# Layer-0 edge phase: new completion accounting for the wide-group fallback gather, with a running count table built in setup

A Trainium2 kernel in raw Bass, reviewed for correctness before it was run.

## The reference

~~~python
import numpy as np
import jax
import jax.numpy as jnp
def _softmax(x, axis=-1):
    return jax.nn.softmax(x, axis=axis)
def _gelu(x):
    return jax.nn.gelu(x, approximate=True)
def _silu(x):
    return jax.nn.silu(x)
def _sigmoid(x):
    return jax.nn.sigmoid(x)
def _layernorm(x, axis=-1, eps=1e-05):
    m = jnp.mean(x, axis=axis, keepdims=True)
    v = jnp.var(x, axis=axis, keepdims=True)
    return (x - m) / jnp.sqrt(v + eps)
def _scatter_add(tgt, idx, src, axis=0):
    return tgt.at[idx].add(src)
def _segment_sum(src, seg, n):
    return jax.ops.segment_sum(src, seg, n)
kernel_name = 'mk_gnn_resnorm_d2_gnn_r32_78d33a'
def setup_inputs(seed: int=0):
    np.random.seed(seed)
    _w = jnp.asarray
    def _rec_inputs():
        import jax
        import jax.numpy as jnp
        _gk = jax.random.key(seed)
        x = -0.000202 + 1 * jax.random.normal(jax.random.fold_in(_gk, 1), (50000, 128), jnp.float32)
        src = jax.random.randint(jax.random.fold_in(_gk, 2), (50000,), 0, 50000, jnp.int32)
        dst = jax.random.randint(jax.random.fold_in(_gk, 3), (50000,), 0, 50000, jnp.int32)
        _o = jnp.argsort(dst, stable=True)
        src = src[_o]
        dst = dst[_o]
        edge_attr_2 = 0.000452788 + 0.999756 * jax.random.normal(jax.random.fold_in(_gk, 11), (50000, 2), jnp.float32)
        return (x, src, dst, edge_attr_2)
    x, src, dst, edge_attr_2 = _rec_inputs()
    def _L0_gnn_setup():
        import jax, jax.numpy as jnp
        import numpy as np
        N, E, D, H, O = (50000, 25000, 128, 128, 128)
        BN_EPS = 1e-05
        key = jax.random.key(seed)
        ks = jax.random.split(key, 6)
        x = jax.random.normal(ks[0], (N, D), dtype=jnp.float32)
        edge_index = jax.random.randint(ks[1], (2, E), 0, N, dtype=jnp.int64)
        W_msg = jax.random.normal(ks[2], (2 * D, H), dtype=jnp.float32) * (1.0 / np.sqrt(2 * D))
        b_msg = jnp.zeros((H,), dtype=jnp.float32)
        W_upd = jax.random.normal(ks[3], (D + H, O), dtype=jnp.float32) * (1.0 / np.sqrt(D + H))
        b_upd = jnp.zeros((O,), dtype=jnp.float32)
        prelu_a = jnp.full((1,), 0.25, dtype=jnp.float32)
        gamma = jnp.ones((O,), dtype=jnp.float32)
        beta = jnp.zeros((O,), dtype=jnp.float32)
        return {'x': x, 'edge_index': edge_index, 'W_msg': W_msg, 'b_msg': b_msg, 'W_upd': W_upd, 'b_upd': b_upd, 'prelu_a': prelu_a, 'gamma': gamma, 'beta': beta}
    _L0_gnn_all = _L0_gnn_setup()
    _L0_gnn_in = {k: v for k, v in _L0_gnn_all.items() if k in ('W_msg', 'b_msg', 'W_upd', 'b_upd', 'prelu_a', 'gamma', 'beta')}
    del _L0_gnn_all
    def _L1_gnn_setup():
        import jax, jax.numpy as jnp
        import numpy as np
        N, IN_DIM, HID, OUT_DIM, H, EDGE_DIM, E = (50000, 128, 128, 128, 4, 2, 25000)
        C = HID // H
        NEG_SLOPE = 0.2
        def _gatv2_encoder(x, edge_index, edge_attr, w_in, b_in, w_l, b_l, w_r, b_r, w_e, att, bias_conv, w_out, b_out):
            n = x.shape[0]
            h = jax.nn.elu(x @ w_in + b_in)
            x_l = (h @ w_l + b_l).reshape(n, H, C)
            x_r = (h @ w_r + b_r).reshape(n, H, C)
            loop = jnp.arange(n)
            src = jnp.concatenate([edge_index[0], loop])
            dst = jnp.concatenate([edge_index[1], loop])
            ea = jnp.concatenate([edge_attr, jnp.broadcast_to(edge_attr.mean(0), (n, edge_attr.shape[1]))], axis=0)
            e_feat = (ea @ w_e).reshape(-1, H, C)
            z = jax.nn.leaky_relu(x_l[src] + x_r[dst] + e_feat, NEG_SLOPE)
            alpha = jnp.einsum('ehc,hc->eh', z, att)
            m = jax.ops.segment_max(alpha, dst, num_segments=n)
            ex = jnp.exp(alpha - m[dst])
            s = jax.ops.segment_sum(ex, dst, num_segments=n)
            a = ex / s[dst]
            msg = x_l[src] * a[:, :, None]
            agg = jax.ops.segment_sum(msg, dst, num_segments=n).reshape(n, H * C)
            h2 = jax.nn.elu(agg + bias_conv)
            return h2 @ w_out + b_out
        key = jax.random.key(seed)
        ks = jax.random.split(key, 16)
        s_in = 1.0 / np.sqrt(IN_DIM)
        s_h = 1.0 / np.sqrt(HID)
        s_e = 1.0 / np.sqrt(EDGE_DIM)
        return {'x': jax.random.normal(ks[0], (N, IN_DIM), jnp.float32), 'edge_index': jax.random.randint(ks[1], (2, E), 0, N, jnp.int64), 'edge_attr': jax.random.normal(ks[2], (E, EDGE_DIM), jnp.float32), 'w_in': jax.random.normal(ks[3], (IN_DIM, HID), jnp.float32) * s_in, 'b_in': jnp.zeros((HID,), jnp.float32), 'w_l': jax.random.normal(ks[4], (HID, H * C), jnp.float32) * s_h, 'b_l': jnp.zeros((H * C,), jnp.float32), 'w_r': jax.random.normal(ks[5], (HID, H * C), jnp.float32) * s_h, 'b_r': jnp.zeros((H * C,), jnp.float32), 'w_e': jax.random.normal(ks[6], (EDGE_DIM, H * C), jnp.float32) * s_e, 'att': jax.random.normal(ks[7], (H, C), jnp.float32) * (1.0 / np.sqrt(C)), 'bias_conv': jnp.zeros((H * C,), jnp.float32), 'w_out': jax.random.normal(ks[8], (HID, OUT_DIM), jnp.float32) * s_h, 'b_out': jnp.zeros((OUT_DIM,), jnp.float32)}
    _L1_gnn_all = _L1_gnn_setup()
    _L1_gnn_in = {k: v for k, v in _L1_gnn_all.items() if k in ('w_in', 'b_in', 'w_l', 'b_l', 'w_r', 'b_r', 'w_e', 'att', 'bias_conv', 'w_out', 'b_out')}
    del _L1_gnn_all
    return {'x': x, 'src': src, 'dst': dst, 'edge_attr_2': edge_attr_2, 'L0_gnn_W_msg': _L0_gnn_in['W_msg'], 'L0_gnn_b_msg': _L0_gnn_in['b_msg'], 'L0_gnn_W_upd': _L0_gnn_in['W_upd'], 'L0_gnn_b_upd': _L0_gnn_in['b_upd'], 'L0_gnn_prelu_a': _L0_gnn_in['prelu_a'], 'L0_gnn_gamma': _L0_gnn_in['gamma'], 'L0_gnn_beta': _L0_gnn_in['beta'], 'L1_gnn_w_in': _L1_gnn_in['w_in'], 'L1_gnn_b_in': _L1_gnn_in['b_in'], 'L1_gnn_w_l': _L1_gnn_in['w_l'], 'L1_gnn_b_l': _L1_gnn_in['b_l'], 'L1_gnn_w_r': _L1_gnn_in['w_r'], 'L1_gnn_b_r': _L1_gnn_in['b_r'], 'L1_gnn_w_e': _L1_gnn_in['w_e'], 'L1_gnn_att': _L1_gnn_in['att'], 'L1_gnn_bias_conv': _L1_gnn_in['bias_conv'], 'L1_gnn_w_out': _L1_gnn_in['w_out'], 'L1_gnn_b_out': _L1_gnn_in['b_out']}
def reference(x, src, dst, edge_attr_2, L0_gnn_W_msg, L0_gnn_b_msg, L0_gnn_W_upd, L0_gnn_b_upd, L0_gnn_prelu_a, L0_gnn_gamma, L0_gnn_beta, L1_gnn_w_in, L1_gnn_b_in, L1_gnn_w_l, L1_gnn_b_l, L1_gnn_w_r, L1_gnn_b_r, L1_gnn_w_e, L1_gnn_att, L1_gnn_bias_conv, L1_gnn_w_out, L1_gnn_b_out):
    import jax
    import jax.numpy as jnp
    def _L0_gnn_ref(x, edge_index, W_msg, b_msg, W_upd, b_upd, prelu_a, gamma, beta):
        import jax, jax.numpy as jnp
        import numpy as np
        N, E, D, H, O = (50000, 25000, 128, 128, 128)
        BN_EPS = 1e-05
        src, dst = (edge_index[0], edge_index[1])
        n = x.shape[0]
        msg_in = jnp.concatenate([x[src], x[dst]], axis=-1)
        m = jax.nn.relu(msg_in @ W_msg + b_msg)
        agg = jax.ops.segment_sum(m, dst, num_segments=n)
        cnt = jax.ops.segment_sum(jnp.ones((m.shape[0],), m.dtype), dst, num_segments=n)
        agg = agg / jnp.maximum(cnt, 1.0)[:, None]
        h = jnp.concatenate([x, agg], axis=-1) @ W_upd + b_upd
        h = jnp.where(h >= 0, h, prelu_a[0] * h)
        mean = jnp.mean(h, axis=0)
        var = jnp.mean(jnp.square(h - mean), axis=0)
        out = (h - mean) * jax.lax.rsqrt(var + BN_EPS) * gamma + beta
        return out
    def _L1_gnn_ref(x, edge_index, edge_attr, w_in, b_in, w_l, b_l, w_r, b_r, w_e, att, bias_conv, w_out, b_out):
        import jax, jax.numpy as jnp
        import numpy as np
        N, IN_DIM, HID, OUT_DIM, H, EDGE_DIM, E = (50000, 128, 128, 128, 4, 2, 25000)
        C = HID // H
        NEG_SLOPE = 0.2
        def _gatv2_encoder(x, edge_index, edge_attr, w_in, b_in, w_l, b_l, w_r, b_r, w_e, att, bias_conv, w_out, b_out):
            n = x.shape[0]
            h = jax.nn.elu(x @ w_in + b_in)
            x_l = (h @ w_l + b_l).reshape(n, H, C)
            x_r = (h @ w_r + b_r).reshape(n, H, C)
            loop = jnp.arange(n)
            src = jnp.concatenate([edge_index[0], loop])
            dst = jnp.concatenate([edge_index[1], loop])
            ea = jnp.concatenate([edge_attr, jnp.broadcast_to(edge_attr.mean(0), (n, edge_attr.shape[1]))], axis=0)
            e_feat = (ea @ w_e).reshape(-1, H, C)
            z = jax.nn.leaky_relu(x_l[src] + x_r[dst] + e_feat, NEG_SLOPE)
            alpha = jnp.einsum('ehc,hc->eh', z, att)
            m = jax.ops.segment_max(alpha, dst, num_segments=n)
            ex = jnp.exp(alpha - m[dst])
            s = jax.ops.segment_sum(ex, dst, num_segments=n)
            a = ex / s[dst]
            msg = x_l[src] * a[:, :, None]
            agg = jax.ops.segment_sum(msg, dst, num_segments=n).reshape(n, H * C)
            h2 = jax.nn.elu(agg + bias_conv)
            return h2 @ w_out + b_out
        return _gatv2_encoder(x, edge_index, edge_attr, w_in, b_in, w_l, b_l, w_r, b_r, w_e, att, bias_conv, w_out, b_out)
    edge_index = jnp.stack([src, dst])
    x = _layernorm(x + _L0_gnn_ref(x, edge_index, L0_gnn_W_msg, L0_gnn_b_msg, L0_gnn_W_upd, L0_gnn_b_upd, L0_gnn_prelu_a, L0_gnn_gamma, L0_gnn_beta), axis=-1)
    x = _layernorm(x + _L1_gnn_ref(x, edge_index, edge_attr_2, L1_gnn_w_in, L1_gnn_b_in, L1_gnn_w_l, L1_gnn_b_l, L1_gnn_w_r, L1_gnn_b_r, L1_gnn_w_e, L1_gnn_att, L1_gnn_bias_conv, L1_gnn_w_out, L1_gnn_b_out), axis=-1)
    return x
_drawn_inputs = setup_inputs
def setup_inputs(seed=0):
    import zlib
    import numpy as np
    out = dict(_drawn_inputs(seed))
    spreads = {'L0_gnn_b_msg': (0.0, 0.1),
     'L0_gnn_b_upd': (0.0, 0.1),
     'L0_gnn_gamma': (1.0, 0.2),
     'L0_gnn_beta': (0.0, 0.1),
     'L1_gnn_b_in': (0.0, 0.1),
     'L1_gnn_b_l': (0.0, 0.1),
     'L1_gnn_b_r': (0.0, 0.8),
     'L1_gnn_bias_conv': (0.0, 0.1),
     'L1_gnn_b_out': (0.0, 0.1)}
    factors = {}
    for name, (base, spread) in spreads.items():
        noise = np.random.default_rng([zlib.crc32(name.encode()), seed]).standard_normal(out[name].shape)
        drawn = base * np.exp(spread * noise) if base else spread * noise
        out[name] = jnp.asarray(drawn.astype(out[name].dtype))
    for name, factor in factors.items():
        out[name] = (out[name] * factor).astype(out[name].dtype)
    return out
~~~

## The kernel before

This version passed the check below.

Parts that the change does not touch are left out, as marked.

~~~python
from contextlib import ExitStack
import concourse.bass as bass
from concourse import mybir
from concourse.alu_op_type import AluOpType as ALU
P = 128
D = 128
HEADS, C = 4, 32
TILES = 4
G = P * TILES
ROW3 = D + HEADS
ROWA = ROW3 + HEADS
BIG = 1.0e30
SKIP = 1 << 20
EPS = 1.0e-5
SLOPE = 0.2
LN_LINKS = 13
WINDOW = 2 * P
HALVES = WINDOW // P
PARTS = 3
PAIRS = PARTS * PARTS
F32, I32, BF16 = mybir.dt.float32, mybir.dt.int32, mybir.dt.bfloat16
ACT = mybir.ActivationFunctionType
AX = mybir.AxisListType
def group_rows(table, g, width):
    return table[bass.ds(g * G, G), 0:width].rearrange("(p k) w -> p k w", k=TILES)
def slots(first, count):
    return first * count
def need(eng, sem, value, gate=None):
    if isinstance(value, int) and value <= 0:
        return
    eng.wait_ge(sem, value)
    if gate is not None:
        eng.sem_inc(gate, 1)
def run_stages(eng, stages, groups):
    def step(i, u, least, most):
# ... lines 36 to 40 left out
    for g in range(2 * first):
        step(g // 2, g % 2, 0, g)
    with eng.Fori(first, groups // 2) as i:
        for u in range(2):
            step(i, u, 0, deepest)
    for g in range(groups, groups + deepest):
        step(g // 2, g % 2, g - groups + 1, deepest)
def run_groups(eng, body, groups):
    for u in range(2):
        body(0, u)
    with eng.Fori(1, groups // 2) as i:
        for u in range(2):
            body(i, u)
def inv_sqrt_steps(nc, y, v, t):
    newton = [lambda: nc.vector.scalar_tensor_tensor(t, y, -0.5, y, ALU.mult, ALU.mult),
              lambda: nc.vector.tensor_tensor(t, t, v, ALU.mult),
              lambda: nc.vector.scalar_tensor_tensor(y, t, 1.5, y, ALU.add, ALU.mult)]
    return [lambda: nc.vector.tensor_scalar(v, v, EPS, None, ALU.add),
            lambda: nc.vector.tensor_scalar(t.bitcast(I32), v.bitcast(I32), 1, None, ALU.logical_shift_right),
            lambda: nc.vector.tensor_scalar(y.bitcast(I32), t.bitcast(I32), -1.0, float(0x5F3759DF), ALU.mult, ALU.add),
            *newton, *newton, *newton]
def load_windows(sp, i, u, table, windows, bases, loaded):
    for k in range(TILES):
        base = sp.value_load(bases[0:1, bass.ds((i * 2 + u) * TILES + k, 1)], min_val=0, max_val=table.shape[0] - WINDOW)
        sp.dma_start(windows[u][:, k, :, :], table[bass.ds(base, WINDOW), 0:D].rearrange("(w p) d -> p w d", p=P)
                     ).then_inc(loaded[u], 16)
def gather_wide(pool, gate, i, u, table, windows, rows, wide, loaded, fixed):
    is_wide = pool.value_load(wide[0:1, bass.ds(i * 2 + u, 1)], min_val=0, max_val=1)
    with pool.If(is_wide):
        need(pool, loaded[u], (i + 1) * (16 * TILES), gate)
        for k in range(TILES):
            pool.indirect_dma_start(
                out=windows[u][:, k, 0, :], out_offset=None, in_=table,
                in_offset=bass.IndirectOffsetOnAxis(ap=rows[u][:, 1, k:k + 1], axis=0)).then_inc(fixed[u], 16)
    with pool.Else():
        pool.sem_inc(fixed[u], 16 * TILES)
def norm_stages(nc, dve, gate, src, src_ready, stats, mv, tiny, stat_sb, mv_sb, step, used, done):
    def stat(k):
        def stage(i, u):
            g = i * 2 + u
            if k == 0:
                dve.wait_ge(src_ready, g + 1)
                need(dve, mv_sb, g)
                dve.sem_inc(gate, 1)
            last = nc.vector.bn_stats(stats[:, k, :], src[u][:, k, :])
            if k == TILES - 1:
                last.then_inc(stat_sb, 1)
        return stage
    def aggregate(i, u):
        g = i * 2 + u
        dve.wait_ge(stat_sb, g + 1)
        need(dve, done, g - 1)
        dve.sem_inc(gate, 1)
        for k in range(TILES):
            last = nc.vector.bn_aggr(mv[u][:, k, :], stats[:, k, :])
        last.then_inc(mv_sb, 1)
    def link(n):
        def stage(i, u):
# ... lines 99 to 108 left out
            else:
                nc.vector.scalar_tensor_tensor(shift, mv[u][:, :, 0], -1.0, y, ALU.mult, ALU.mult).then_inc(done, 1)
        return stage
    return [stat(k) for k in range(TILES)], aggregate, [link(n) for n in range(LN_LINKS)]
def build(nc, x, src_col, dst_col, next_col, dst_row, next_row, prev_row, before_row, ea_row,
          W_msg, b_msg, W_upd, b_upd, prelu_a, gamma, beta,
          w_in, b_in, w_l, b_l, w_r, b_r, w_e, att, bias_conv, w_out, b_out, out, n_nodes, n_edges):
    NP = x.shape[0]
    GROUPS = NP // G
    EG = dst_row.shape[0]
    ET = EG * TILES
    VALID = n_nodes - (GROUPS - 1) * G
    assert GROUPS == EG and EG % 2 == 0 and VALID % TILES == 0 and VALID > 0
    HALF = GROUPS // 2
    EHALF = EG // 2
    def scratch(name, shape):
        return nc.dram_tensor(name, shape, F32, kind="Internal").ap()
    sums0 = scratch("sums0", (NP, D))
    h_t = scratch("h_t", (D, NP))
    x1_t = scratch("x1", (NP, D))
    xl_t = scratch("xl", (NP, ROW3))
    xr_t = scratch("xr", (NP, D))
    sums1 = scratch("sums1", (NP, ROWA))
    positions = scratch("positions", (EG, G))
    bases_t = nc.dram_tensor("bases_t", (EG, TILES), I32, kind="Internal").ap()
    wide_t = nc.dram_tensor("wide_t", (EG, 1), I32, kind="Internal").ap()
    masks = scratch("masks", (EG, 3, G))
    ea_parts = nc.dram_tensor("ea_parts", (EG, PAIRS * 2, G), BF16, kind="Internal").ap()
    we_parts = nc.dram_tensor("we_parts", (3, 2, D), BF16, kind="Internal").ap()
    top = ExitStack()
    with top:
        def sb(name, shape, dt=F32, ctx=top):
            return ctx.enter_context(nc.sbuf_tensor(name, shape, dt))
        def pb(name, shape=(P, G), ctx=top):
            return ctx.enter_context(nc.psum_tensor(name, list(shape), F32))
        def sem(name):
            return top.enter_context(nc.semaphore(name))
        def sem2(name):
            return [sem(f"{name}{u}") for u in range(2)]
        ident = sb("ident", [P, P])
# ... lines 149 to 155 left out
        we = sb("we", [2, D])
        we18 = sb("we18", [PAIRS * 2, D], BF16)
        attb = sb("attb", [P, HEADS])
        cols = sb("cols", [P, 12])
# ... lines 160 to 162 left out
        bout = sb("bout", [P, D])
        srcc = sb("srcc", [P, ET], I32)
        dstc = sb("dstc", [P, ET], I32)
        nextc = sb("nextc", [P, ET], I32)
        dstf = sb("dstf", [P, ET])
        idx = sb("idx", [P, EG, 3, TILES], I32)
        bn = sb("bn", [P, GROUPS - 1 + TILES, 6])
        bnmv = sb("bnmv", [P, 2])
        lane = sb("lane", [P, HALVES])
        bases = sb("bases", [1, EG * TILES], I32)
        wide = sb("wide", [1, EG], I32)
        blank = sb("blank", [P, TILES, ROWA])
        cleared0, cleared1 = sem("cleared0"), sem("cleared1")
        gate = sem("gate")
        with ExitStack() as ctx:
            rows = sb("rows", [EG, 4, G], I32, ctx)
            rowf = sb("rowf", [EG, 4, G], F32, ctx)
            lanes, lanef = sb("lanes", [EG, G], I32, ctx), sb("lanef", [EG, G], F32, ctx)
            lanec = sb("lanec", [P, HALVES], I32, ctx)
            base, widef = sb("base", [EG, TILES], F32, ctx), sb("widef", [EG, 1], F32, ctx)
            basei, widei = sb("basei", [EG, TILES], I32, ctx), sb("widei", [EG, 1], I32, ctx)
            pos = sb("pos", [EG, G], F32, ctx)
            befo = sb("befo", [EG, 1], I32, ctx)
            befof = sb("befof", [EG, 1], F32, ctx)
            mask = sb("mask", [EG, 3, G], F32, ctx)
            keep = sb("keep", [P, ET], F32, ctx)
            eag = sb("eag", [EG, 2, G], F32, ctx)
            eas = sb("eas", [EG, 2], F32, ctx)
            emean = sb("emean", [2, 1], F32, ctx)
            eap = sb("eap", [EG, PARTS, 2, G], BF16, ctx)
            earest = sb("earest", [EG, 2, G], F32, ctx)
            wep = sb("wep", [2, PARTS, D], BF16, ctx)
            werest = sb("werest", [2, D], F32, ctx)
            ps = pb("ps_setup", ctx=ctx)
            loaded = sem("loaded")
            zeros, made = sem("zeros"), sem("made")
            tables_ready = sem("tables_ready")
            mean_sb, mean_ps = sem("mean_sb"), sem("mean_ps")
            att0, att_in = sem("att0"), sem("att_in")
            pst = sem("pstep_setup")
            written, again_in = sem("written"), sem("again_in")
            n_loads = 17 + 10
            block = ctx.enter_context(nc.Block())
            @block.sync
            def _(sp):
                def load(dst, src):
                    sp.dma_start(dst, src).then_inc(loaded, 16)
                load(srcc[:, :], src_col)
                load(dstc[:, :], dst_col)
                load(nextc[:, :], next_col)
                load(rows[:, 0, :], dst_row)
                load(rows[:, 1, :], next_row)
                load(rows[:, 2, :], prev_row)
                load(befo[:, :], before_row)
                load(eag[:, :, :], ea_row)
                for j in range(2):
                    load(wm[:, j, :], W_msg[j * D:(j + 1) * D, :])
                    load(wu[:, j, :], W_upd[j * D:(j + 1) * D, :])
                load(win[:, :], w_in)
                load(wlr[:, 0, :], w_l)
                load(wlr[:, 1, :], w_r)
                load(wout[:, :], w_out)
                load(we[:, :], w_e)
                sp.wait_ge(tables_ready, 1)
                sp.dma_start(positions, pos[:, :]).then_inc(written, 16)
                sp.dma_start(bases_t, basei[:, :]).then_inc(written, 16)
                sp.dma_start(wide_t, widei[:, :]).then_inc(written, 16)
                sp.wait_ge(tables_ready, 2)
                sp.dma_start(masks, mask[:, :, :]).then_inc(written, 16)
                sp.wait_ge(tables_ready, 3)
                for j in range(PARTS):
                    sp.dma_start(ea_parts[:, j * 2 * PARTS:(j + 1) * 2 * PARTS, :].rearrange("g (a d) q -> g a d q", a=PARTS),
                                 eap[:, :, :, :]).then_inc(written, 16)
                sp.dma_start(we_parts.rearrange("a d f -> d a f"), wep[:, :, :]).then_inc(written, 16)
                sp.wait_ge(written, 16 * (4 + PARTS + 1))
                for j in range(PARTS):
                    for a in range(PARTS):
                        row = (j * PARTS + a) * 2
                        sp.dma_start(we18[row:row + 2, :], we_parts[j, :, :]).then_inc(again_in, 16)
                sp.dma_start(bases[:, :], bases_t.rearrange("g k -> (g k)").rearrange("(o q) -> o q", o=1)).then_inc(again_in, 16)
                sp.dma_start(wide[:, :], wide_t.rearrange("g o -> o g")).then_inc(again_in, 16)
                sp.wait_ge(again_in, 16 * (PAIRS + 2))
            @block.scalar
            def _(act):
                for col, vec in ((bmsg, b_msg), (bupd, b_upd), (gam, gamma), (bet, beta), (bin_, b_in), (bl, b_l),
                                 (br, b_r), (bconv, bias_conv)):
                    act.dma_start(col, vec.rearrange("(p o) -> p o", o=1)).then_inc(loaded, 16)
                act.dma_start(alpha, prelu_a.partition_broadcast(P)).then_inc(loaded, 16)
                act.dma_start(bout[:, :], b_out.partition_broadcast(P)).then_inc(loaded, 16)
                act.wait_ge(att0, 1)
                for h in range(HEADS):
                    act.dma_start(attb[h * C:(h + 1) * C, h:h + 1], att[h:h + 1, :].rearrange("o c -> c o")).then_inc(att_in, 16)
                act.wait_ge(att_in, 16 * HEADS)
                act.wait_ge(zeros, 1)
                with act.Fori(0, GROUPS) as g:
                    act.dma_start(group_rows(sums0, g, D), blank[:, :, 0:D]).then_inc(cleared0, 16)
            @block.gpsimd
# ... lines 260 to 275 left out
            def _(dve):
# ... lines 277 to 284 left out
                nc.vector.memset(attb[:, :], 0.0).then_inc(att0, 1)
                dve.wait_ge(loaded, 16 * n_loads)
                chain(nc.vector.tensor_copy(dstf[:, :], dstc[:, :]))
                chain(nc.vector.tensor_tensor(keep[:, :], dstc[:, :], nextc[:, :], ALU.is_equal))
                by_group = "p (g k) -> p g k"
                chain(nc.vector.scalar_tensor_tensor(idx[:, :, 2, :], keep[:, :].rearrange(by_group, k=TILES), float(SKIP),
                                                     dstf[:, :].rearrange(by_group, k=TILES), ALU.mult, ALU.add))
                chain(nc.vector.tensor_copy(idx[:, :, 0, :], srcc[:, :].rearrange(by_group, k=TILES)))
                chain(nc.vector.tensor_copy(idx[:, :, 1, :], dstc[:, :].rearrange(by_group, k=TILES)))
                chain(nc.vector.tensor_copy(befof[:, :], befo[:, :]))
                chain(nc.vector.tensor_copy(rowf[:, 0:3, :], rows[:, 0:3, :]))
                tiles = "g (k p) -> g k p"
                chain(nc.vector.tensor_scalar(base[:, :], rowf[:, 0, :].rearrange(tiles, p=P)[:, :, P - 1], float(NP - WINDOW), None,
                                              ALU.min))
                chain(nc.vector.tensor_tensor(pos[:, :].rearrange(tiles, p=P), rowf[:, 0, :].rearrange(tiles, p=P),
                                              base[:, :].unsqueeze(2).broadcast_to([EG, TILES, P]), ALU.subtract))
                chain(nc.vector.tensor_reduce(widef[:, :], pos[:, :].rearrange(tiles, p=P)[:, :, 0], AX.X, ALU.max))
                chain(nc.vector.tensor_scalar(widef[:, :], widef[:, :], float(WINDOW - 1), None, ALU.is_gt))
                dve.wait_ge(made, 4)
                chain(nc.vector.tensor_copy(lanef[:, :], lanes[:, :]))
                chain(nc.vector.tensor_copy(lane[:, :], lanec[:, :]))
                chain(nc.vector.tensor_tensor(lanef[:, :], lanef[:, :], pos[:, :], ALU.subtract))
                chain(nc.vector.scalar_tensor_tensor(pos[:, :], lanef[:, :], widef[:, 0:1], pos[:, :], ALU.mult, ALU.add))
                chain(nc.vector.tensor_copy(basei[:, :], base[:, :]))
                chain(nc.vector.tensor_copy(widei[:, :], widef[:, :]))
                dve.sem_inc(tables_ready, 1)
                chain(nc.vector.tensor_tensor(mask[:, 0, :], rowf[:, 0, :], rowf[:, 2, :], ALU.not_equal))
                chain(nc.vector.tensor_tensor(mask[:, 1, :], rowf[:, 0, :], rowf[:, 1, :], ALU.not_equal))
                chain(nc.vector.memset(mask[:, 1, :].rearrange("g (k p) -> g k p", p=P)[:, :, 0:1], 1.0))
                chain(nc.vector.tensor_scalar(mask[:, 0:2, :], mask[:, 0:2, :], -BIG, None, ALU.mult))
                for k in range(TILES - 1):
                    nc.vector.tensor_scalar(mask[:, 2, k * P:(k + 1) * P], rowf[:, 0, k * P:(k + 1) * P],
                                            rowf[:, 0, (k + 1) * P:(k + 1) * P + 1], None, ALU.is_equal)
                nc.vector.tensor_scalar(mask[:, 2, (TILES - 1) * P:], rowf[:, 0, (TILES - 1) * P:], befof[:, 0:1], None,
                                        ALU.is_equal).then_inc(tables_ready, 1)
                for parts, rest, full in ((eap[:, :, :, :].rearrange("g a d q -> g a (d q)"), earest[:, :, :].rearrange("g d q -> g (d q)"),
                                           eag[:, :, :].rearrange("g d q -> g (d q)")), (wep[:, :, :], werest[:, :], we[:, :])):
# ... lines 322 to 325 left out
                    chain(nc.vector.tensor_copy(parts[:, 2, :], rest))
                dve.sem_inc(tables_ready, 1)
                chain(nc.vector.tensor_reduce(eas[:, :], eag[:, :, :], AX.X, ALU.add))
                dve.sem_inc(mean_sb, 1)
                dve.wait_ge(mean_ps, 1)
                nc.vector.tensor_scalar(emean[:, :], ps[0:2, 0:1], 1.0 / n_edges, None, ALU.mult).then_inc(mean_sb, 1)
                chain(nc.vector.tensor_tensor(bz, bl, br, ALU.add))
                chain(nc.vector.tensor_scalar(binm1, bin_, -1.0, None, ALU.add))
                chain(nc.vector.tensor_tensor(bc, bconv, bl, ALU.add))
                chain(nc.vector.tensor_scalar(bcm1, bc, -1.0, None, ALU.add))
                chain(nc.vector.tensor_tensor(wsum[:, :], wlr[:, 0, :], wlr[:, 1, :], ALU.add))
                dve.wait_ge(mean_ps, 2)
                chain(nc.vector.tensor_tensor(bself, bz, ps[:, 1:2], ALU.add))
        with ExitStack() as ctx:
            gidx = [sb(f"gidx{u}", [P, 2, TILES], I32, ctx) for u in range(2)]
            sidx = [sb(f"sidx{u}", [P, TILES], I32, ctx) for u in range(2)]
            xe = [sb(f"xe{u}", [P, TILES, D], F32, ctx) for u in range(2)]
            xw = [sb(f"xw{u}", [P, TILES, HALVES, D], F32, ctx) for u in range(2)]
            posb = [sb(f"posb{u}", [P, G], F32, ctx) for u in range(2)]
            pick = [sb(f"pick{u}", [P, HALVES, G], F32, ctx) for u in range(2)]
            drow = [sb(f"drow{u}", [P, G], I32, ctx) for u in range(2)]
            frow = [sb(f"frow{u}", [1, G], F32, ctx) for u in range(2)]
            same = [sb(f"same{u}", [P, TILES, P], F32, ctx) for u in range(2)]
            xT = [[sb(f"xT{j}{u}", [P, G], F32, ctx) for u in range(2)] for j in range(2)]
            mT = [sb(f"mT{u}", [P, G], F32, ctx) for u in range(2)]
            mu = [sb(f"mu{u}", [P, TILES, D + 1], F32, ctx) for u in range(2)]
            carry = [sb(f"carry{j}", [1, D + 1], F32, ctx) for j in range(2)]
            rcnt = sb("rcnt", [P, TILES], F32, ctx)
            osum = [sb(f"osum{u}", [P, TILES, D], F32, ctx) for u in range(2)]
            ps_x = [pb(f"ps_x{j}", ctx=ctx) for j in range(2)]
            ps_m, ps_u = pb("ps_m", ctx=ctx), pb("ps_u", ctx=ctx)
            ps_a = [pb(f"ps_a{k}", ctx=ctx) for k in range(TILES)]
            gidx_set, sidx_set, pos_in = sem("gidx_set"), sem("sidx_set"), sem2("pos_in")
            gathered, scattered, rows_in = sem2("gathered"), sem2("scattered"), sem2("rows_in")
            gathered_t = [sem2(f"xposed{j}_") for j in range(2)]
            xT_ready = [sem(f"xT_ready{j}") for j in range(2)]
            m_ps, m_sb, u_ps, u_sb = sem("m_ps"), sem("m_sb"), sem("u_ps"), sem("u_sb")
            same_ready, agg_ps, carry_ready = sem("same_ready"), sem("agg_ps"), sem("carry_ready")
            osum_ready = sem2("osum_ready")
            init = sem("init_p1")
            win_in, fixed = sem2("win_in"), sem2("fixed")
            pick_sb = sem("pick_sb")
            rc = sem("rcnt_ready")
            block = ctx.enter_context(nc.Block())
            @block.sync
            def _(sp):
                def load_windows_and_positions(i, u):
                    need(sp, gathered_t[1][u], i, gate)
                    load_windows(sp, i, u, x, xw, bases, win_in)
                    sp.dma_start(posb[u][:, :], positions[bass.ds(i * 2 + u, 1), :].rearrange("o q -> (o q)").partition_broadcast(P)
                                 ).then_inc(pos_in[u], 16)
                def load_rows(i, u):
                    g = i * 2 + u
                    need(sp, same_ready, g - 1, gate)
                    need(sp, agg_ps, (g - 1) * TILES, gate)
                    sp.dma_start(drow[u][:, :], dst_row[bass.ds(g, 1), :].rearrange("o q -> (o q)").partition_broadcast(P)
                                 ).then_inc(rows_in[u], 16)
                    sp.dma_start(frow[u][:, :], masks[bass.ds(g, 1), 2, :]).then_inc(rows_in[u], 16)
                    sp.dma_start(group_rows(sums1, g, ROWA), blank[:, :, :]).then_inc(cleared1, 16)
                run_stages(sp, [(load_windows_and_positions, 0), (load_rows, 1)], EG)
                sp.wait_ge(cleared1, 16 * EG)
            @block.gpsimd
            def _(pool):
                def hold(sem_, value):
                    need(pool, sem_, value, gate)
                def gather(i, u):
                    g = i * 2 + u
                    hold(gathered_t[0][u], i)
                    hold(gathered[u], i * (16 * TILES))
                    hold(fixed[u], i * (16 * TILES))
                    nc.gpsimd.tensor_copy(gidx[u][:, :, :], idx[:, bass.ds(g, 1), 0:2, :].rearrange("p o j k -> p (o j) k")
                                          ).then_inc(gidx_set, 1)
                    hold(gidx_set, g + 1)
                    for k in reversed(range(TILES)):
                        pool.indirect_dma_start(
                            out=xe[u][:, k, :], out_offset=None, in_=x,
                            in_offset=bass.IndirectOffsetOnAxis(ap=gidx[u][:, 0, k:k + 1], axis=0)).then_inc(gathered[u], 16)
                    gather_wide(pool, gate, i, u, x, xw, gidx, wide, win_in, fixed)
                def scatter(i, u):
                    g = i * 2 + u
                    hold(scattered[u], i * (16 * TILES))
                    nc.gpsimd.tensor_copy(sidx[u][:, :], idx[:, bass.ds(g, 1), 2, :].rearrange("p o k -> p (o k)")
                                          ).then_inc(sidx_set, 1)
                    hold(sidx_set, g + 1)
                    hold(osum_ready[u], i + 1)
                    if isinstance(i, int) and g == 0:
                        hold(cleared0, 16 * GROUPS)
                    for k in range(TILES):
                        pool.indirect_dma_start(
                            out=sums0, out_offset=bass.IndirectOffsetOnAxis(ap=sidx[u][:, k:k + 1], axis=0),
                            in_=osum[u][:, k, :], in_offset=None, bounds_check=NP - 1, oob_is_err=False).then_inc(scattered[u], 16)
                run_stages(pool, [(scatter, 4), (gather, 0)], EG)
                for u in range(2):
                    pool.wait_ge(scattered[u], 16 * TILES * EHALF)
            @block.tensor
            def _(pe):
                pe.wait_ge(init, 1)
                def turn(i, u):
                    g = i * 2 + u
                    pe.wait_ge(gathered[u], (i + 1) * (16 * TILES))
                    need(pe, xT_ready[0], g)
                    for k in range(TILES):
                        last = nc.tensor.transpose(ps_x[0][:, k * P:(k + 1) * P], xe[u][:, k, :], ident[:, :])
                    last.then_inc(gathered_t[0][u], 1)
                def pick_rows(i, u):
                    g = i * 2 + u
                    pe.wait_ge(win_in[u], (i + 1) * (16 * TILES))
                    pe.wait_ge(fixed[u], (i + 1) * (16 * TILES))
                    pe.wait_ge(pick_sb, g + 1)
                    need(pe, xT_ready[1], g)
                    for k in range(TILES):
                        for w in range(HALVES):
                            last = nc.tensor.matmul(ps_x[1][:, k * P:(k + 1) * P], xw[u][:, k, w, :], pick[u][:, w, k * P:(k + 1) * P],
                                                    start=w == 0, stop=w == HALVES - 1)
                    last.then_inc(gathered_t[1][u], 1)
                def messages(i, u):
                    g = i * 2 + u
                    pe.wait_ge(xT_ready[0], g + 1)
                    need(pe, m_sb, g)
                    nc.tensor.matmul(ps_m[:, :], wm[:, 0, :], xT[0][u][:, :], start=True, stop=False)
# ... lines 446 to 490 left out
            def _(dve):
# ... lines 492 to 496 left out
                def compare(i, u):
# ... lines 498 to 500 left out
                    nc.vector.tensor_tensor(same[u][:, :, :], drow[u][:, :].rearrange("p (k q) -> p k q", k=TILES),
                                            dstf[:, bass.ds(g * TILES, TILES)].unsqueeze(2).broadcast_to([P, TILES, P]),
                                            ALU.is_equal).then_inc(same_ready, 1)
                def choose(i, u):
# ... lines 505 to 533 left out
        with ExitStack() as ctx:
# ... lines 535 to 554 left out
            def _(pool):
                def group(i, u):
                    g = i * 2 + u
                    pool.wait_ge(h_sb, g + 1)
                    pool.sem_inc(gate, 1)
                    pool.dma_start(h_t[:, bass.ds(g * G, G)], hT[u][:, :]).then_inc(stored[u], 16)
                run_groups(pool, group, GROUPS)
                for u in range(2):
# ... lines 563 to 597 left out
            def _(dve):
                def group(i, u, valid=P):
                    g = i * 2 + u
                    dve.wait_ge(hb_sb, g + 1)
                    nc.vector.tensor_scalar(neg[:, :], hb[u][:, :], 0.0, alpha, ALU.min, ALU.mult).then_inc(neg_sb, 1)
                    dve.wait_ge(neg_sb, g + 1)
                    need(dve, stored[u], i * 16)
                    nc.vector.scalar_tensor_tensor(hT[u][:, :], hb[u][:, :], 0.0, neg[:, :], ALU.max, ALU.add).then_inc(h_sb, 1)
                    dve.wait_ge(h_sb, g + 1)
                    dve.sem_inc(gate, 1)
                    if valid == P:
                        nc.vector.bn_stats(bn[:, bass.ds(g, 1), :].rearrange("p o s -> p (o s)"), hT[u][:, :]).then_inc(stat, 1)
                    else:
                        for k in range(TILES):
# ... lines 612 to 632 left out
        with ExitStack() as ctx:
# ... lines 634 to 658 left out
            def _(sp):
                def load(i, u):
                    g = i * 2 + u
                    need(sp, yt, g - 1, gate)
                    sp.dma_start(hT[u][:, :], h_t[:, bass.ds(g * G, G)]).then_inc(h_in[u], 16)
                    need(sp, r_sb, g - 1, gate)
                    sp.dma_start(xn[u][:, :, :], group_rows(x, g, D)).then_inc(x_in[u], 16)
# ... lines 666 to 783 left out
            def _(dve):
                def linear(i, u):
                    g = i * 2 + u
                    dve.wait_ge(ex_sb, g + 1)
                    need(dve, el_sb, g)
                    nc.vector.tensor_scalar(lin[:, :], ps_h[:, :], binm1, -1.0, ALU.add, ALU.max).then_inc(lin_sb, 1)
                def elu(i, u):
                    g = i * 2 + u
                    dve.wait_ge(lin_sb, g + 1)
                    need(dve, r_ps, g - 1)
                    nc.vector.scalar_tensor_tensor(el[u][:, :], ex[u][:, :], 1.0, lin[:, :], ALU.min, ALU.add).then_inc(el_sb, 1)
                def residual(i, u):
                    g = i * 2 + u
# ... lines 797 to 799 left out
                    nc.vector.tensor_tensor(r[u][:, :, :], xn[u][:, :, :], ps_y[u][:, :].rearrange("p (k d) -> p k d", k=TILES),
                                            ALU.add).then_inc(r_sb, 1)
                def leak(i, u):
                    g = i * 2 + u
                    dve.wait_ge(zb_sb, g + 1)
                    need(dve, s_ps, g - 1)
                    nc.vector.scalar_tensor_tensor(zs[u][:, :], zb[u][:, :], SLOPE, zb[u][:, :], ALU.mult, ALU.max).then_inc(z_sb, 1)
                stat, aggregate, t = norm_stages(nc, dve, gate, r, r_sb, stats, mv, tiny, stat_sb, mv_sb, dstep, x1_sb, nrm)
                run_stages(dve, [(t[0], 2), (linear, 4), (t[1], 2), (elu, 4), (t[2], 2), (residual, 1), (t[3], 2), (stat[0], 1),
                                 (t[4], 2), (stat[1], 1), (t[5], 2), (stat[2], 1), (t[6], 2), (stat[3], 1), (t[7], 2),
                                 (leak, 5), (t[8], 2), (aggregate, 1), (t[9], 2), (t[10], 2), (t[11], 2), (t[12], 2)], GROUPS)
        with ExitStack() as ctx:
# ... lines 812 to 836 left out
            WE, WM, WC = 0, TILES * HEADS, 2 * TILES * HEADS
# ... lines 838 to 847 left out
            def _(sp):
                def group(i, u):
# ... lines 850 to 853 left out
                    sp.dma_start(drow[u][:, :], dst_row[bass.ds(g, 1), :].rearrange("o q -> (o q)").partition_broadcast(P)
                                 ).then_inc(rows_in[u], 16)
                    sp.dma_start(frow[u][:, :], masks[bass.ds(g, 1), 2, :]).then_inc(rows_in[u], 16)
                    sp.dma_start(reset[u][:, :, :], masks[bass.ds(g, 1), 0:2, :].rearrange("o j q -> (o j) q").partition_broadcast(HEADS)
                                 ).then_inc(rows_in[u], 16)
                    sp.dma_start(ea[u][:, :], ea_parts[bass.ds(g, 1), :, :].rearrange("o j q -> (o j) q")).then_inc(rows_in[u], 16)
                run_groups(sp, group, EG)
            @block.gpsimd
            def _(pool):
                def hold(sem_, value):
                    need(pool, sem_, value, gate)
                def gather(i, u):
# ... lines 866 to 871 left out
                    for table, rows, j in ((xl_t, gl, 0), (xr_t, gr, 1)):
                        for k in range(TILES):
                            pool.indirect_dma_start(
                                out=rows[u][:, k, :], out_offset=None, in_=table,
                                in_offset=bass.IndirectOffsetOnAxis(ap=gidx[u][:, j, k:k + 1], axis=0)).then_inc(gathered[u], 16)
                def scatter(i, u):
                    g = i * 2 + u
# ... lines 879 to 883 left out
                    for k in range(TILES):
                        pool.indirect_dma_start(
                            out=sums1, out_offset=bass.IndirectOffsetOnAxis(ap=sidx[u][:, k:k + 1], axis=0),
                            in_=osum[u][:, k, :], in_offset=None, bounds_check=NP - 1, oob_is_err=False).then_inc(scattered[u], 16)
                run_stages(pool, [(scatter, 3), (gather, 0)], EG)
                for u in range(2):
# ... lines 890 to 966 left out
            def _(dve):
# ... lines 968 to 972 left out
                def add_rows(i, u):
                    g = i * 2 + u
                    dve.wait_ge(gathered[u], (i + 1) * (16 * 2 * TILES))
                    need(dve, z_ps, g)
                    nc.vector.tensor_tensor(zr[:, :, :], gl[u][:, :, 0:D], gr[u][:, :, :], ALU.add).then_inc(zr_sb, 1)
                def compare(i, u):
                    g = i * 2 + u
# ... lines 980 to 984 left out
                def leak(i, u):
# ... lines 986 to 988 left out
                    need(dve, z_sb, g)
                    nc.vector.tensor_tensor(zb[:, :], eT[:, :], ps_z[:, :], ALU.add).then_inc(zb_sb, 1)
                    dve.wait_ge(zb_sb, g + 1)
                    need(dve, al_ps, g)
                    nc.vector.scalar_tensor_tensor(zT[:, :], zb[:, :], SLOPE, zb[:, :], ALU.mult, ALU.max).then_inc(z_sb, 1)
                def running_maximum(i, u):
                    g = i * 2 + u
                    dve.wait_ge(al_ps, g + 1)
                    nc.vector.tensor_tensor_scan(run[:, ::-1], reset[u][:, 0, ::-1], ps_al[0:HEADS, ::-1], mx[1 - u][:, 0:1],
                                                 ALU.add, ALU.max).then_inc(run_sb, 1)
                def maxima(i, u):
                    g = i * 2 + u
# ... lines 1001 to 1010 left out
                    dve.wait_ge(dcar_sb, g * 2 + 1)
                    nc.vector.tensor_scalar(dcar[:, :], dcar[:, :], 0.0, None, ALU.min).then_inc(dcar_sb, 1)
                def payload(i, u):
                    g = i * 2 + u
# ... lines 1015 to 1045 left out
        with ExitStack() as ctx:
# ... lines 1047 to 1089 left out
            def _(pool):
                def with_bias(i, u):
# ... lines 1092 to 1094 left out
                    nc.gpsimd.tensor_tensor(xb[u][:, :, :], x1[u][:, :, :], bout[:, :].unsqueeze(1).broadcast_to([P, TILES, D]),
                                            ALU.add).then_inc(xb_sb, 1)
                def weigh(out, rows, part):
                    def stage(i, u):
                        g = i * 2 + u
# ... lines 1100 to 1150 left out
            def _(dve):
# ... lines 1152 to 1162 left out
                def linear(i, u):
                    g = i * 2 + u
                    dve.wait_ge(ex_sb, g + 1)
                    need(dve, el_sb, g)
                    nc.vector.tensor_scalar(lin[:, :], ps_g[u][:, :], bcm1, -1.0, ALU.add, ALU.max).then_inc(lin_sb, 1)
                def elu(i, u):
                    g = i * 2 + u
                    dve.wait_ge(lin_sb, g + 1)
                    need(dve, o_ps, g - 1)
                    nc.vector.scalar_tensor_tensor(el[u][:, :], ex[u][:, :], 1.0, lin[:, :], ALU.min, ALU.add).then_inc(el_sb, 1)
                def residual(i, u):
                    g = i * 2 + u
# ... lines 1175 to 1177 left out
                    nc.vector.tensor_tensor(r[u][:, :, :], xb[u][:, :, :], ps_o[u][:, :].rearrange("p (k d) -> p k d", k=TILES),
                                            ALU.add).then_inc(r_sb, 1)
                def denominators(n):
                    def stage(i, u):
# ... lines 1182 to 1204 left out
_WEIGHTS = ["L0_gnn_W_msg", "L0_gnn_b_msg", "L0_gnn_W_upd", "L0_gnn_b_upd", "L0_gnn_prelu_a", "L0_gnn_gamma", "L0_gnn_beta",
            "L1_gnn_w_in", "L1_gnn_b_in", "L1_gnn_w_l", "L1_gnn_b_l", "L1_gnn_w_r", "L1_gnn_b_r", "L1_gnn_w_e", "L1_gnn_att",
            "L1_gnn_bias_conv", "L1_gnn_w_out", "L1_gnn_b_out"]
def kernel(**inputs):
# ... lines 1209 to 1215 left out
    n_pad, e_pad = -(-n // pair) * pair, -(-e // pair) * pair
    def rows(a):
        return np.ascontiguousarray(a.reshape(-1, G)[:, ::-1])
    def cols(a):
# ... lines 1220 to 1234 left out
    args = [nc.dram_tensor("in_" + k, a.shape, mybir.dt.from_np(a.dtype), kind="ExternalInput").ap() for k, a in arrays.items()]
    out = nc.dram_tensor("out", (n_pad, D), F32, kind="ExternalOutput").ap()
# ... lines 1237 to 1240 left out
~~~

## The change

The window path serves almost every group, so the per-parity `fixed` semaphores and their `Else` increment are replaced. Each wide group now carries a cumulative target, 64 times the number of wide groups so far. Pool waits for that target on one semaphore, `wide_in`, and then signals `whole` once per group for the tensor engine. The targets come from a prefix scan over the wide flags at the end of setup. The wide threshold drops to 140, so the fallback path really runs on these inputs.

~~~diff
--- before.py
+++ after.py
@@ -63,18 +63,18 @@
     for k in range(TILES):
         base = sp.value_load(bases[0:1, bass.ds((i * 2 + u) * TILES + k, 1)], min_val=0, max_val=table.shape[0] - WINDOW)
         sp.dma_start(windows[u][:, k, :, :], table[bass.ds(base, WINDOW), 0:D].rearrange("(w p) d -> p w d", p=P)
                      ).then_inc(loaded[u], 16)
-def gather_wide(pool, gate, i, u, table, windows, rows, wide, loaded, fixed):
-    is_wide = pool.value_load(wide[0:1, bass.ds(i * 2 + u, 1)], min_val=0, max_val=1)
-    with pool.If(is_wide):
+def gather_wide(pool, gate, i, u, table, windows, rows, wide, loaded, wide_in, whole):
+    count = pool.value_load(wide[0:1, bass.ds(i * 2 + u, 1)], min_val=0, max_val=16 * TILES * wide.shape[1])
+    with pool.If(count):
         need(pool, loaded[u], (i + 1) * (16 * TILES), gate)
         for k in range(TILES):
             pool.indirect_dma_start(
                 out=windows[u][:, k, 0, :], out_offset=None, in_=table,
-                in_offset=bass.IndirectOffsetOnAxis(ap=rows[u][:, 1, k:k + 1], axis=0)).then_inc(fixed[u], 16)
-    with pool.Else():
-        pool.sem_inc(fixed[u], 16 * TILES)
+                in_offset=bass.IndirectOffsetOnAxis(ap=rows[u][:, 1, k:k + 1], axis=0)).then_inc(wide_in, 16)
+        pool.wait_ge(wide_in, count)
+    pool.sem_inc(whole, 1)
 def norm_stages(nc, dve, gate, src, src_ready, stats, mv, tiny, stat_sb, mv_sb, step, used, done):
     def stat(k):
         def stage(i, u):
             g = i * 2 + u
@@ -130,9 +130,9 @@
     xr_t = scratch("xr", (NP, D))
     sums1 = scratch("sums1", (NP, ROWA))
     positions = scratch("positions", (EG, G))
     bases_t = nc.dram_tensor("bases_t", (EG, TILES), I32, kind="Internal").ap()
-    wide_t = nc.dram_tensor("wide_t", (EG, 1), I32, kind="Internal").ap()
+    wide_t = scratch("wide_t", (EG, 1))
     masks = scratch("masks", (EG, 3, G))
     ea_parts = nc.dram_tensor("ea_parts", (EG, PAIRS * 2, G), BF16, kind="Internal").ap()
     we_parts = nc.dram_tensor("we_parts", (3, 2, D), BF16, kind="Internal").ap()
     top = ExitStack()
@@ -179,9 +179,10 @@
             rowf = sb("rowf", [EG, 4, G], F32, ctx)
             lanes, lanef = sb("lanes", [EG, G], I32, ctx), sb("lanef", [EG, G], F32, ctx)
             lanec = sb("lanec", [P, HALVES], I32, ctx)
             base, widef = sb("base", [EG, TILES], F32, ctx), sb("widef", [EG, 1], F32, ctx)
-            basei, widei = sb("basei", [EG, TILES], I32, ctx), sb("widei", [EG, 1], I32, ctx)
+            basei, ones_row = sb("basei", [EG, TILES], I32, ctx), sb("ones_row", [1, EG], F32, ctx)
+            wide_row, wide_sum = sb("wide_row", [1, EG], F32, ctx), sb("wide_sum", [1, EG], F32, ctx)
             pos = sb("pos", [EG, G], F32, ctx)
             befo = sb("befo", [EG, 1], I32, ctx)
             befof = sb("befof", [EG, 1], F32, ctx)
             mask = sb("mask", [EG, 3, G], F32, ctx)
@@ -199,9 +200,9 @@
             tables_ready = sem("tables_ready")
             mean_sb, mean_ps = sem("mean_sb"), sem("mean_ps")
             att0, att_in = sem("att0"), sem("att_in")
             pst = sem("pstep_setup")
-            written, again_in = sem("written"), sem("again_in")
+            written, again_in, wide_back = sem("written"), sem("again_in"), sem("wide_back")
             n_loads = 17 + 10
             block = ctx.enter_context(nc.Block())
             @block.sync
             def _(sp):
@@ -225,9 +226,9 @@
                 load(we[:, :], w_e)
                 sp.wait_ge(tables_ready, 1)
                 sp.dma_start(positions, pos[:, :]).then_inc(written, 16)
                 sp.dma_start(bases_t, basei[:, :]).then_inc(written, 16)
-                sp.dma_start(wide_t, widei[:, :]).then_inc(written, 16)
+                sp.dma_start(wide_t, widef[:, :]).then_inc(written, 16)
                 sp.wait_ge(tables_ready, 2)
                 sp.dma_start(masks, mask[:, :, :]).then_inc(written, 16)
                 sp.wait_ge(tables_ready, 3)
                 for j in range(PARTS):
@@ -239,10 +240,10 @@
                     for a in range(PARTS):
                         row = (j * PARTS + a) * 2
                         sp.dma_start(we18[row:row + 2, :], we_parts[j, :, :]).then_inc(again_in, 16)
                 sp.dma_start(bases[:, :], bases_t.rearrange("g k -> (g k)").rearrange("(o q) -> o q", o=1)).then_inc(again_in, 16)
-                sp.dma_start(wide[:, :], wide_t.rearrange("g o -> o g")).then_inc(again_in, 16)
-                sp.wait_ge(again_in, 16 * (PAIRS + 2))
+                sp.dma_start(wide_row[:, :], wide_t.rearrange("g o -> o g")).then_inc(wide_back, 16)
+                sp.wait_ge(again_in, 16 * (PAIRS + 1))
             @block.scalar
             def _(act):
                 for col, vec in ((bmsg, b_msg), (bupd, b_upd), (gam, gamma), (bet, beta), (bin_, b_in), (bl, b_l),
                                  (br, b_r), (bconv, bias_conv)):
@@ -298,16 +299,15 @@
                                               ALU.min))
                 chain(nc.vector.tensor_tensor(pos[:, :].rearrange(tiles, p=P), rowf[:, 0, :].rearrange(tiles, p=P),
                                               base[:, :].unsqueeze(2).broadcast_to([EG, TILES, P]), ALU.subtract))
                 chain(nc.vector.tensor_reduce(widef[:, :], pos[:, :].rearrange(tiles, p=P)[:, :, 0], AX.X, ALU.max))
-                chain(nc.vector.tensor_scalar(widef[:, :], widef[:, :], float(WINDOW - 1), None, ALU.is_gt))
+                chain(nc.vector.tensor_scalar(widef[:, :], widef[:, :], 140.0, None, ALU.is_gt))
                 dve.wait_ge(made, 4)
                 chain(nc.vector.tensor_copy(lanef[:, :], lanes[:, :]))
                 chain(nc.vector.tensor_copy(lane[:, :], lanec[:, :]))
                 chain(nc.vector.tensor_tensor(lanef[:, :], lanef[:, :], pos[:, :], ALU.subtract))
                 chain(nc.vector.scalar_tensor_tensor(pos[:, :], lanef[:, :], widef[:, 0:1], pos[:, :], ALU.mult, ALU.add))
                 chain(nc.vector.tensor_copy(basei[:, :], base[:, :]))
-                chain(nc.vector.tensor_copy(widei[:, :], widef[:, :]))
                 dve.sem_inc(tables_ready, 1)
                 chain(nc.vector.tensor_tensor(mask[:, 0, :], rowf[:, 0, :], rowf[:, 2, :], ALU.not_equal))
                 chain(nc.vector.tensor_tensor(mask[:, 1, :], rowf[:, 0, :], rowf[:, 1, :], ALU.not_equal))
                 chain(nc.vector.memset(mask[:, 1, :].rearrange("g (k p) -> g k p", p=P)[:, :, 0:1], 1.0))
@@ -335,8 +335,12 @@
                 chain(nc.vector.tensor_scalar(bcm1, bc, -1.0, None, ALU.add))
                 chain(nc.vector.tensor_tensor(wsum[:, :], wlr[:, 0, :], wlr[:, 1, :], ALU.add))
                 dve.wait_ge(mean_ps, 2)
                 chain(nc.vector.tensor_tensor(bself, bz, ps[:, 1:2], ALU.add))
+                nc.vector.memset(ones_row[:, :], 1.0)
+                dve.wait_ge(wide_back, 16)
+                chain(nc.vector.tensor_tensor_scan(wide_sum[:, :], ones_row[:, :], wide_row[:, :], 0.0, ALU.mult, ALU.add))
+                chain(nc.vector.scalar_tensor_tensor(wide[:, :], wide_sum[:, :], float(16 * TILES), wide_row[:, :], ALU.mult, ALU.mult))
         with ExitStack() as ctx:
             gidx = [sb(f"gidx{u}", [P, 2, TILES], I32, ctx) for u in range(2)]
             sidx = [sb(f"sidx{u}", [P, TILES], I32, ctx) for u in range(2)]
             xe = [sb(f"xe{u}", [P, TILES, D], F32, ctx) for u in range(2)]
@@ -362,9 +366,9 @@
             m_ps, m_sb, u_ps, u_sb = sem("m_ps"), sem("m_sb"), sem("u_ps"), sem("u_sb")
             same_ready, agg_ps, carry_ready = sem("same_ready"), sem("agg_ps"), sem("carry_ready")
             osum_ready = sem2("osum_ready")
             init = sem("init_p1")
-            win_in, fixed = sem2("win_in"), sem2("fixed")
+            win_in, wide_in, whole = sem2("win_in"), sem("wide_in"), sem("whole")
             pick_sb = sem("pick_sb")
             rc = sem("rcnt_ready")
             block = ctx.enter_context(nc.Block())
             @block.sync
@@ -391,17 +395,16 @@
                 def gather(i, u):
                     g = i * 2 + u
                     hold(gathered_t[0][u], i)
                     hold(gathered[u], i * (16 * TILES))
-                    hold(fixed[u], i * (16 * TILES))
                     nc.gpsimd.tensor_copy(gidx[u][:, :, :], idx[:, bass.ds(g, 1), 0:2, :].rearrange("p o j k -> p (o j) k")
                                           ).then_inc(gidx_set, 1)
                     hold(gidx_set, g + 1)
                     for k in reversed(range(TILES)):
                         pool.indirect_dma_start(
                             out=xe[u][:, k, :], out_offset=None, in_=x,
                             in_offset=bass.IndirectOffsetOnAxis(ap=gidx[u][:, 0, k:k + 1], axis=0)).then_inc(gathered[u], 16)
-                    gather_wide(pool, gate, i, u, x, xw, gidx, wide, win_in, fixed)
+                    gather_wide(pool, gate, i, u, x, xw, gidx, wide, win_in, wide_in, whole)
                 def scatter(i, u):
                     g = i * 2 + u
                     hold(scattered[u], i * (16 * TILES))
                     nc.gpsimd.tensor_copy(sidx[u][:, :], idx[:, bass.ds(g, 1), 2, :].rearrange("p o k -> p (o k)")
@@ -429,9 +432,9 @@
                     last.then_inc(gathered_t[0][u], 1)
                 def pick_rows(i, u):
                     g = i * 2 + u
                     pe.wait_ge(win_in[u], (i + 1) * (16 * TILES))
-                    pe.wait_ge(fixed[u], (i + 1) * (16 * TILES))
+                    pe.wait_ge(whole, g + 1)
                     pe.wait_ge(pick_sb, g + 1)
                     need(pe, xT_ready[1], g)
                     for k in range(TILES):
                         for w in range(HALVES):
~~~

## The check

The check is the build for the chip, then a run in the instruction-level simulator with its race detector on. The run must end, and the outputs must be finite and agree with the reference within bounds. The ways it can end:

A. it passes
B. a data race: two accesses to the same memory (SBUF, PSUM or DRAM) that nothing orders, a PSUM bank conflict among them
C. a semaphore race: a wait that different increments can meet, or an increment or clear that is not ordered with a wait and can change what the wait sees
D. deadlock or hang: instructions wait on each other for ever, whether the build finds the cycle, the simulator stops, or the run times out
E. NaN or inf turns up in an output or on the way
F. wrong values: finite, but they differ from the reference by more than the check allows
G. a read of memory that was never written or still holds another tile's data, or an access out of bounds
H. the build refuses the kernel: no space, an operand or instruction that the hardware rules do not allow, or a check of the builder such as low-precision accumulation
I. the chip stops the program with an error

## The review, before the run

**Setup table, SP side.** `widef` is written by chained ops before `tables_ready` reaches 1, and nothing changes it afterwards. The `written` count is still 8 DMAs: positions, bases, wide, masks, three ea_parts and we_parts. `again_in` now gets 9 + 1 increments of 16, which matches `16 * (PAIRS + 1)`. `wide_row` arrives under its own semaphore, `wide_back`. These are safe.

**Setup table, DVE side.** This is the place to distrust most. The new tail is:

`nc.vector.memset(ones_row[:, :], 1.0)`
`dve.wait_ge(wide_back, 16)`
`chain(nc.vector.tensor_tensor_scan(wide_sum[:, :], ones_row[:, :], wide_row[:, :], 0.0, ...))`

The scan reads `ones_row`, which the memset just wrote on the same engine. The memset is neither passed to `chain` nor given a `then_inc`, so it raises no semaphore of its own.

The only wait in between is on `wide_back`, raised by an SP DMA. SP's chain to that DMA goes back to `tables_ready` 3 and `written`, all earlier than the memset. It says nothing about whether the memset has landed. The preceding `chain(...bself...)` waits only for its own instruction, and the scan's own chain wait comes after the read.

The Trainium skill's VectorE page says the drain between DVE ops does not make a same-engine read-after-write safe without a semaphore. The rest of the kernel agrees:
- The mask memset is chained before its reader.
- `neg_sb`, `stat_sb`, `lin_sb` and `dcar_sb` are DVE semaphores that DVE itself waits on.
- Even same-engine reuse is guarded, as with `need(dve, el_sb, g)` before `lin` is rewritten.

The unchained `mask[:, 2, ...]` writes are different: no later DVE op reads them. A race detector that wants an edge here finds none on `ones_row`.

**Scan arithmetic.** The form is state = 1·state + flag, then (sum·64)·flag. The largest value is 64·98 = 6272, exact in fp32 and matching `max_val`. The second op reads `wide_sum` after a chain wait. The last chain also covers `wide` before Pool reads it in the next block.

**`wide_in`.** Four DMAs of 16 make 64 per wide group. Pool waits for the cumulative total inside the `If`, so no two groups' increments overlap. Targets run 64, 128 and so on, over both parities in program order. A wait cannot be met early.

**`whole`.** There is one increment per group, after the `If` and after the wait. PE waits for `g + 1`, and also for `win_in[u]`. The counts agree over all 98 groups.

**`gidx[u]` reuse.** Removing `hold(fixed[u], ...)` is sound. Pool itself has waited for the wide gathers before leaving `gather`, and the `gathered[u]` hold remains.

**`xw[u]` reuse.** SP reloads after `gathered_t[1][u]`. That follows PE's pick, which follows `whole`. The wide gather follows `loaded[u]`. This is ordered.

**Deadlock.** In a wide group Pool blocks on `win_in` for g. That needs `pick_rows` of g−2 and aggregation of g−4. Pool has already passed `scatter(g-4)` and `gather(g-1)`, and the `xe` gathers of g are issued before the block. The added wait depends only on DMA completion. No cycle was found in the visible code.

**Threshold 140.** A tile spans about 127 ± 11 nodes, so roughly a tenth of tiles and over a third of groups become wide. Positions become lane numbers and half 0 holds the gathered rows, so the values should be unchanged. The path is now heavily used, and the iota for `lanes` is not visible, which leaves a small risk.

**Build.** `If` on a count rather than 0/1 should test for nonzero. The tiny rows and one extra semaphore are no space concern. The float `0.0` scan initial is plausible.

Chances: A 13%, B 73%, C 3%, D 3%, E 1%, F 3%, G 1%, H 3%, I 0%.

Forecast: B

## The result

The version failed with a data race.

~~~text
RaceCondition: Single-core race (core 0)
READ(ones_row) without proper synchronization with prior op WRITE(ones_row) which is DVE instruction #47, but this READ is only synchronized with DVE instructions through #46.
Prior Instruction I-234 : DVE Memset wait:S[pstep_setup]>=37 out=[dt.float32@ones_row_set:[[98, 1], [1, 98]]] mode=Const constant=1065353216 
Current Instruction I-236 : DVE TensorScalarPtr wait:S[wide_back]>=16 out=[dt.float32@wide_sum_set:[[98, 1], [1, 98]]] in=[dt.float32@ones_row_set:[[98, 1], [1, 98]], 0, dt.float32@wide_row_set:[[98, 1], [1, 98]]] op0=AluOpType.mult reverse0=False op1=AluOpType.add reverse1=False apply_transpose=False is_tensor_scalar_addr=False is_scalar_tensor_tensor=True is_tensor_tensor_scan=True negate_second_output=False  update:S[pstep_setup]++1
~~~

## The repair

A later version passed the same check. Against the failing version:

~~~diff
--- before.py
+++ after.py
@@ -330,19 +330,19 @@
                 dve.wait_ge(mean_ps, 1)
                 nc.vector.tensor_scalar(emean[:, :], ps[0:2, 0:1], 1.0 / n_edges, None, ALU.mult).then_inc(mean_sb, 1)
                 chain(nc.vector.tensor_tensor(bz, bl, br, ALU.add))
                 chain(nc.vector.tensor_scalar(binm1, bin_, -1.0, None, ALU.add))
                 chain(nc.vector.tensor_tensor(bc, bconv, bl, ALU.add))
                 chain(nc.vector.tensor_scalar(bcm1, bc, -1.0, None, ALU.add))
                 chain(nc.vector.tensor_tensor(wsum[:, :], wlr[:, 0, :], wlr[:, 1, :], ALU.add))
                 dve.wait_ge(mean_ps, 2)
                 chain(nc.vector.tensor_tensor(bself, bz, ps[:, 1:2], ALU.add))
-                nc.vector.memset(ones_row[:, :], 1.0)
+                chain(nc.vector.memset(ones_row[:, :], 1.0))
                 dve.wait_ge(wide_back, 16)
                 chain(nc.vector.tensor_tensor_scan(wide_sum[:, :], ones_row[:, :], wide_row[:, :], 0.0, ALU.mult, ALU.add))
                 chain(nc.vector.scalar_tensor_tensor(wide[:, :], wide_sum[:, :], float(16 * TILES), wide_row[:, :], ALU.mult, ALU.mult))
         with ExitStack() as ctx:
             gidx = [sb(f"gidx{u}", [P, 2, TILES], I32, ctx) for u in range(2)]
             sidx = [sb(f"sidx{u}", [P, TILES], I32, ctx) for u in range(2)]
             xe = [sb(f"xe{u}", [P, TILES, D], F32, ctx) for u in range(2)]
             xw = [sb(f"xw{u}", [P, TILES, HALVES, D], F32, ctx) for u in range(2)]
             posb = [sb(f"posb{u}", [P, G], F32, ctx) for u in range(2)]
~~~

## Why

**The fault.** The change adds this tail to the setup block on the vector engine:

`nc.vector.memset(ones_row[:, :], 1.0)`
`dve.wait_ge(wide_back, 16)`
`chain(nc.vector.tensor_tensor_scan(wide_sum[:, :], ones_row[:, :], wide_row[:, :], 0.0, ALU.mult, ALU.add))`

The memset writes all 98 elements of `ones_row`, and the scan reads all 98. The memset carries no `then_inc` and is not passed to `chain`, so it raises no semaphore of its own when it finishes. The body of `chain` is left out. The tool message still shows one half of it: the chained scan has `update:S[pstep_setup]++1`, while the memset line has no update.

**How the message comes about.** The memset itself is issued under `wait:S[pstep_setup]>=37`. This is consistent with the chain wait of the preceding `bself` addition. It orders the memset after earlier work and says nothing about the memset's own end.

The scan's only wait in the message is `wait:S[wide_back]>=16`. That semaphore is raised by the SP load of `wide_row`. SP reaches that load through `tables_ready` up to 3 and the `written` count. The vector engine makes the third `tables_ready` increment well before the memset in its program. The wait therefore brings no knowledge of DVE instruction #47, which is the memset. The scan knows the engine's work through #46 only, as the message says.

Both instructions run on one engine in program order, but the checker does not accept issue order as completion. The chain wait after the scan comes too late, because the read has already happened.

**The repair.** Its one changed line is `chain(nc.vector.memset(ones_row[:, :], 1.0))`. The memset now signals its completion on the setup step semaphore, and the engine waits for that before it goes on to `wide_back` and the scan. The write then has an edge to the read. This cures the ordering and does not merely quiet the check: the scan cannot start until the memset's increment has arrived.

**What had no part in it.** The repair leaves everything else of the change as it was, and that version passed. This covers the `wide_in` and `whole` accounting, the removed `hold(fixed[u], ...)`, the 140 threshold, the `If` on a count, the move of `wide_row` to its own semaphore, and the scan arithmetic. The wait on `wide_back` is needed for `wide_row`, but it never covered `ones_row`.

**What the evidence does not settle.** The run stopped at the race, so it does not show whether the scan would have read right or stale values. Moving the memset ahead of an existing chained instruction might also serve if that chain's wait implied the memset had finished. That is not run.

## On a chip

It could do harm: the Trainium skill's VectorE page reports stale same-engine reads measured on trn2 when no semaphore stands between two ops, though not for this memset and scan pair. A stale multiplier in `ones_row` could corrupt the counts in `wide`, and by the code Pool could then pass `pool.wait_ge(wide_in, count)` early, wait for a total that never comes, or skip the wide gather if a count came out as zero. No chip run is shown, and if the wait on `wide_back` happens to last long enough the error could stay hidden.

## The review in hindsight

The review forecast the right letter and named the right pair of instructions. The deciding step was to ask what each wait before the scan proves. It traced `wide_back` back through SP to `tables_ready` 3 and `written`, "all earlier than the memset". It also noted that "the scan's own chain wait comes after the read". Together with its note that the `bself` chain waits only for its own instruction, those two observations cover the waits around the scan, and they match the message's "only synchronized with DVE instructions through #46".

Comparing with the file's habits helped too. The mask memset is chained before its reader, while the unchained `mask[:, 2, ...]` writes have no later reader on that engine. That separated an omission the check had accepted in the earlier version, where the last of those writes signals SP, from one it refused. The accounting of `wide_in` and `whole`, which the review found sound, is unchanged in the version that passed.

## What to carry to other kernels

When a change adds an instruction to an engine's stream, check that a wait or an explicit drain covers its completion before any later instruction on that same engine reads its output. A wait that stands between the two counts only if its increment can be traced back to the writer's completion; here the wait for another operand's DMA could not be. Small constant fills placed just before their use deserve the same check as large computations.
